# A change to a kernel

A Trainium2 kernel in raw Bass. Each change is traced through the code before it is run; then its result is given, and at the end why.

## The inputs

From the reference program:

~~~python
kernel_name = 'mk_seq_preln_d1_jaxref_r8_724a04'
_drawn_inputs = setup_inputs
def setup_inputs(seed: int=0):
    np.random.seed(seed)
    _w = jnp.asarray
    def _L0_attn_setup():
        import jax, jax.numpy as jnp
        import numpy as np
        B, S, D, H = (4, 1024, 128, 16)
        HD = D // H
        def elu_feature_map(x):
            return jax.nn.elu(x) + 1.0
        key = jax.random.key(seed)
        k1, k2, k3 = jax.random.split(key, 3)
        x = jax.random.normal(k1, (B, S, D), dtype=jnp.float32)
        w_qkv = jax.random.normal(k2, (3 * D, D), dtype=jnp.float32) * D ** (-0.5)
        w_out = jax.random.normal(k3, (D, D), dtype=jnp.float32) * D ** (-0.5)
        return {'x': x, 'w_qkv': w_qkv, 'w_out': w_out}
    _L0_attn_in = _L0_attn_setup()
    def _L0_ffn_setup():
        import jax, jax.numpy as jnp
        import numpy as np
        import math
        B, S, H, I, E = (4, 256, 128, 512, 8)
        TOP_K = 2
        CAPACITY_FACTOR = 1.25
        key = jax.random.key(seed)
        k1, k2, k3, k4, k5 = jax.random.split(key, 5)
        x = jax.random.normal(k1, (B, S, H), dtype=jnp.float32)
        W_router = jax.random.normal(k2, (E, H), dtype=jnp.float32) * (1.0 / math.sqrt(H))
        b_router = jnp.zeros((E,), dtype=jnp.float32)
        experts_inter = jax.random.normal(k3, (E, H, I), dtype=jnp.float32) * 0.02
        experts_out = jax.random.normal(k4, (E, I, H), dtype=jnp.float32) * 0.02
        return {'x': x, 'W_router': W_router, 'b_router': b_router, 'experts_inter': experts_inter, 'experts_out': experts_out}
    _L0_ffn_in = _L0_ffn_setup()
    _d = {'L0_attn_x': _L0_attn_in['x'], 'L0_attn_w_qkv': _L0_attn_in['w_qkv'], 'L0_attn_w_out': _L0_attn_in['w_out'], 'L0_ffn_W_router': _L0_ffn_in['W_router'], 'L0_ffn_b_router': _L0_ffn_in['b_router'], 'L0_ffn_experts_inter': _L0_ffn_in['experts_inter'], 'L0_ffn_experts_out': _L0_ffn_in['experts_out']}
    _x0 = _d['L0_attn_x']
    _d['L0_attn_x'] = jax.random.normal(jax.random.fold_in(jax.random.key(seed), 1), (8, 1024, 128), dtype=_x0.dtype)
    del _x0
    return _d
def setup_inputs(seed=0):
    import zlib
    import numpy as np
    out = dict(_drawn_inputs(seed))
    spreads = {'L0_ffn_b_router': (0.0, 0.8)}
    factors = {'L0_ffn_experts_inter': 2.682}
    for name, (base, spread) in spreads.items():
        noise = np.random.default_rng([zlib.crc32(name.encode()), seed]).standard_normal(out[name].shape)
        drawn = base * np.exp(spread * noise) if base else spread * noise
        out[name] = jnp.asarray(drawn.astype(out[name].dtype))
    for name, factor in factors.items():
        out[name] = (out[name] * factor).astype(out[name].dtype)
    return out
~~~

## The kernel

This version passes the check below. Parts that the changes do not touch are left out, as marked.

~~~python
from contextlib import ExitStack
import concourse.bass as bass
from concourse import mybir
F32 = mybir.dt.float32
F32R = mybir.dt.float32r
BF16 = mybir.dt.bfloat16
I32 = mybir.dt.int32
U32 = mybir.dt.uint32
ALU = mybir.AluOpType
ACT = mybir.ActivationFunctionType
AX = mybir.AxisListType
P = 128
HEADS = 16
TOP = 2
LN_EPS = 1e-5
NORM_MIN = 1e-6
ON_QUEUE = 16
# ... lines 18 to 31 left out
def wait(eng, sem, value, most=None):
    if isinstance(value, int):
        if most is not None:
            value = min(value, most)
        if value <= 0:
            return
    eng.wait_ge(sem, value)
class Chain:
    def __init__(self, eng, sem, per, first=0):
        self.eng, self.sem, self.per, self.first = eng, sem, per, first
    def begin(self, b):
        self.base, self.j = (b.n - self.first) * self.per, 0
# ... lines 44 to 48 left out
    def after(self, j):
        self.eng.wait_ge(self.sem, self.base + j)
# ... lines 51 to 54 left out
def moe_layer(nc, x, w_qkv, w_out, w_router, b_router, w_inter, w_exp_out, out):
    NB, S, D = x.shape
    E, _, I = w_inter.shape
    TILES = S // P
    CH = 2
    TC = TILES // CH
    HD = D // HEADS
    CAP = -(-NB * S * 5 // (E * 4))
    ET = CAP // P
    PAIR = 2
    NCH = ET // PAIR
    IB = I // P
    PAY = D + 2 * E
    ROWS = NB * S * TOP
    ON = D + HEADS
    AHEAD = 2
    CHUNKS = E * NCH
    KEPT = 16
    TURNS = 4
    READ_AT = 20
    GROUP = E // 2
    ORDER = [(m, e) for m in range(NCH - 2) for e in range(E)] + [
        (m, g + e) for g in (0, GROUP) for m in (NCH - 2, NCH - 1) for e in range(GROUP)]
    FIRST_AT = CHUNKS - GROUP
    FULL = TILES * TOP * 16
    EARLY = 4
    FIRST_SUMS = 4
    HALF = TILES // 2
    QUARTERS = [(0, t, t + TILES // FIRST_SUMS) for t in range(0, TILES, TILES // FIRST_SUMS)]
    HALVES = [(r, t, t + HALF) for r in range(1, NB - 2) for t in (0, HALF)]
    ENDS = [(NB - 2, 0, TILES), (NB - 1, 0, HALF), (NB - 1, HALF, TILES)]
    PIECES = QUARTERS + HALVES + ENDS
    LOADS = [(0, 0, TILES)] + HALVES + ENDS
    LOAD_OF = [0] * FIRST_SUMS + [1 + k for k in range(len(LOADS) - 1)]
    STORES = [(0, t, t + HALF, FIRST_SUMS) for t in (0, HALF)] + [
        (r, lo, hi, FIRST_SUMS + 1 + k) for k, (r, lo, hi) in enumerate(HALVES + ENDS)]
    WIDE = 8
    COLD = (2,)
    assert D == P and CAP % P == 0 and ET % PAIR == 0 and TC * P == 512
# ... lines 94 to 101 stand in the diff
    w2_v = w_exp_out.rearrange("e (c p) h -> e p c h", p=P)
    with ExitStack() as ctx:
        def sb(name, shape, dt=F32):
            return ctx.enter_context(nc.sbuf_tensor(name, shape, dt))
        def sem(name):
            return ctx.enter_context(nc.semaphore(name))
        bank = [ctx.enter_context(nc.psum_tensor(f"bank{i}", [P, 512], F32)) for i in range(8)]
        ident = sb("ident", [P, P])
        ident_bf = sb("ident_bf", [P, P], BF16)
        before = sb("before", [P, P], BF16)
        ones_bf = sb("ones_bf", [P, P], BF16)
        head_mask = sb("head_mask", [P, HEADS, HD])
# ... lines 114 to 120 left out
        pair_id = sb("pair_id", [P, NB, TILES])
        xs = sb("xs", [P, NB, TILES, PAY])
# ... lines 123 to 133 left out
        with nc.sbuf_tensor("ends", [P, NB], F32) as ends, \
                nc.sbuf_tensor("key", [P, NB], F32) as key, \
                nc.sbuf_tensor("rank", [P, NB], F32) as rank:
            pass
        total = sb("total", [P, 3, TILES])
        chosen = sb("chosen", [P, TOP, TILES, E])
        with nc.sbuf_tensor("lower", [P, NB, NB], F32) as lower:
            pass
# ... lines 142 to 144 left out
        with nc.sbuf_tensor("same", [P, NB, NB], F32) as same:
            pass
        over = sb("over", [P, TILES, E])
        place = sb("place", [P, TILES, E])
        with nc.sbuf_tensor("group", [P, NB, E], F32) as group, nc.sbuf_tensor("in_end", [P, NB, E], F32) as in_end:
            pass
        place_k = sb("place_k", [P, TOP, TILES, E])
        with nc.sbuf_tensor("turn_end", [P, TURNS, NB], I32) as turn_end, \
                nc.sbuf_tensor("turn_of", [P, NB], I32) as turn_of:
            pass
        mask_bf = sb("mask_bf", [P, TILES, E], BF16)
        seen = sb("seen", [P, NB + 1, E], BF16)
        choice = sb("choice", [P, TOP, TILES])
        spot = sb("spot", [P, NB, TOP, TILES], I32)
        limit = sb("limit", [P, NCH])
        needs = sb("needs", [P, NCH, E], I32)
# ... lines 161 to 166 stand in the diff
        with nc.sbuf_tensor("w_raw_t", [P, 4, P], F32) as w_raw_t:
            pass
        w2_hl = [sb(f"w2_{h}", [P, E, IB, D], F32R) for h in ("hi", "lo")]
        with nc.sbuf_tensor("x1t", [P, CH, 512], F32) as x1t:
            pass
        rt_hl = [sb(f"rt_{h}", [P, 2, PAIR * P], F32R) for h in ("hi", "lo")]
        with nc.sbuf_tensor("w_raw", [P, 4, P], F32) as w_raw:
            pass
        with nc.sbuf_tensor("short", [P, NCH, E, NB - 1], F32) as short, \
                nc.sbuf_tensor("late", [P, NCH, E], F32) as late, \
                nc.sbuf_tensor("not_full", [P, NB, E], F32) as not_full, \
                nc.sbuf_tensor("last_chunk", [P, NB, E], F32) as last_chunk, \
                nc.sbuf_tensor("last_of", [P, NB], F32) as last_of:
            pass
        yt = sb("yt", [P, 2, PAIR * P])
        with nc.sbuf_tensor("w1", [P, E, I], F32) as w1:
# ... lines 183 to 189 stand in the diff
                nc.sbuf_tensor("centre", [P, P], F32) as centre, \
                nc.sbuf_tensor("raise_bf", [1, P], BF16) as raise_bf:
            pass
        yo = sb("yo", [P, KEPT, PAIR, D])
        with nc.sbuf_tensor("picked", [P, TURNS + 1, NB, NB], F32) as picked, \
                nc.sbuf_tensor("reach", [P, NB, TURNS], F32) as reach, \
                nc.sbuf_tensor("sorted_f", [P, TURNS + 1, NB], F32) as sorted_f:
            pass
# ... lines 198 to 203 stand in the diff
        phik = sb("phik", [P, CH, 512])
        phiqt = sb("phiqt", [P, 2, CH, 512])
        on = sb("on", [P, CH, 512])
        ot = sb("ot", [P, CH, 512])
        w_out_in, wr_raw_in, wr_turned, wr_kept = (sem(s) for s in ("w_out_in", "wr_raw_in", "wr_turned", "wr_kept"))
        w_in, wr_in = sem("w_in"), sem("wr_in")
        x_in = [sem(f"x_in{u}") for u in range(2)]
        const_z, const_done, payload_ids = sem("const_z"), sem("const_done"), sem("payload_ids")
        x_first = sem("x_first")
        empty_set, empty_stored = sem("empty_set"), sem("empty_stored")
        ones_set = sem("ones_set")
        wr_summed, wr_centred = sem("wr_summed"), sem("wr_centred")
        w_turned, w_kept, w_lifted, w_set = sem("w_turned"), sem("w_kept"), sem("w_lifted"), sem("w_set")
        spread_chain, newton_chain, var_ready, log_ready, root_ready, ln_ready, xn_ready = (
            sem(s) for s in ("spread_chain", "newton_chain", "var_ready", "log_ready", "root_ready", "ln_ready",
                             "xn_ready"))
        half_normed = sem("half_normed")
        stats1_ready, stats2_ready = sem("stats1_ready"), sem("stats2_ready")
# ... lines 222 to 231 left out
        y_made, x1_ready = sem("y_made"), sem("x1_ready")
# ... lines 233 to 239 left out
        pos_made, spots_ready = sem("pos_made"), sem("spots_ready")
        sent = [sem(f"sent{b}") for b in range(NB - 1)]
        landed, limits_set, counts_made, needs_chain, needs_set, ends_chain, order_chain, order_set = (
            sem(s) for s in ("landed", "limits_set", "counts_made", "needs_chain", "needs_set", "ends_chain",
                             "order_chain", "order_set"))
        reach_chain = sem("reach_chain")
        rows_in = [sem(f"rows_in{e}") for e in range(E)]
        w1_in, centre_set = sem("w1_in"), sem("centre_set")
        w1_centred, w1_hi_ready, w1_lo_ready = sem("w1_centred"), sem("w1_hi_ready"), sem("w1_lo_ready")
        w2_in = [sem(f"w2_in{u}") for u in range(2)]
        w2_hi_ready, w2_lo_ready, r_turned, rt_hi_ready, rt_lo_ready = (
            sem(s) for s in ("w2_hi_ready", "w2_lo_ready", "r_turned", "rt_hi_ready", "rt_lo_ready"))
# ... lines 252 to 260 stand in the diff
            return b_o0 if c == 1 and isinstance(s.n, int) and s.n == 0 else b_k
        b_t = [b_t0, b_t1]
        GT0, KV0 = 160, 320
        POS0 = TILES * E
        def run(eng, step, first, last, loop):
            def doer(b, t, last_t):
                def do(work, k, *part, first=0):
                    if t - k >= first and last_t - k < NB:
                        work(b.shift(-k), *part)
                return do
            for t in range(first, loop[0]):
                step(doer(Seq.fixed(t), t, t), t)
# ... lines 273 to 278 left out
        def walk(rows, hidden, late, last):
            rows(0)
            for c in range(CHUNKS):
                if c + 1 < CHUNKS:
                    rows(c + 1)
# ... lines 284 to 295 left out
        need_last = stats[:, 0].rearrange("p a b -> p (a b)")[:, 0:CHUNKS].bitcast(I32)
        block = ctx.enter_context(nc.Block())
        @block.sync
        def _(sp):
            def load_x(b):
                wait(sp, x_in[b.u], b.half * ON_QUEUE)
                sp.dma_start(xs[:, b.n, :, 0:D], x_v[b.n]).then_inc(x_in[b.u], ON_QUEUE)
            sp.dma_start(xs[:, 0, 0:HALF, 0:D], x_v[0][:, 0:HALF]).then_inc(x_first, ON_QUEUE)
            sp.dma_start(xs[:, 0, HALF:TILES, 0:D], x_v[0][:, HALF:TILES]).then_inc(x_in[0], ON_QUEUE)
            sp.dma_start(w_raw[:, 0:3, :], w_qkv.rearrange("(c p) d -> p c d", p=P)).then_inc(w_in, ON_QUEUE)
            sp.dma_start(w_raw[:, 3, :], w_out).then_inc(w_out_in, ON_QUEUE)
            sp.dma_start(wr_raw[:], w_router).then_inc(wr_raw_in, ON_QUEUE)
            sp.dma_start(bias_e[:], b_router.rearrange("(a e) -> a e", a=1).to_broadcast([P, E])).then_inc(wr_in, ON_QUEUE)
            load_x(Seq.fixed(1))
            with sp.Fori(1, NB // 2) as i:
                for u in range(2):
                    load_x(Seq(i * 2 + u, u, i))
            sp.wait_ge(empty_set, 2)
            for e in range(E):
                sp.dma_start(blank_v[e], empty[:].rearrange("p t c -> p (t c)")).then_inc(empty_stored, ON_QUEUE)
            def load_w2(e):
                wait(sp, w2_lo_ready, e - 1)
                sp.dma_start(w2[:, e % 2], w2_v[e]).then_inc(w2_in[e % 2], ON_QUEUE)
            load_w2(0)
            load_w2(1)
            for e in range(E):
# ... lines 322 to 330 stand in the diff
                                               max_val=CHUNKS // TURNS * (PAIR * ON_QUEUE)) for k in range(TURNS)])
            def load_pairs(n):
                r, lo, hi = LOADS[n]
                if r == EARLY and lo == 0:
                    sp.wait_ge(h_made, CHUNKS * 2)
                if lo == 0:
                    for k in range(TURNS):
                        sp.wait_ge(shared[k], landings[r][k])
                sp.dma_start(pair(r)[:, :, lo:hi], shares_v[numbers[r]][:, :, lo:hi]).then_inc(pair_in[n], ON_QUEUE)
            numbers, landings = [], []
            sp.wait_ge(needs_set, 1)
            for c in range(CHUNKS):
                m, e = ORDER[c]
                wait(sp, yo_ready, c - E + 1)
                early = sp.value_load(needs[0:1, m, e:e + 1], min_val=1, max_val=NB - 1)
                latest = sp.value_load(need_last[0:1, m * E + e:m * E + e + 1], min_val=FULL, max_val=2 * FULL)
                sp.wait_ge(landed, early)
                sp.wait_ge(sent[0], latest)
                sp.dma_start(rows[:, c % E].rearrange("p t c -> p (t c)"), places_v[e, m]).then_inc(rows_in[c % E], ON_QUEUE)
                if 0 <= c - READ_AT < NB:
                    if c == READ_AT:
                        sp.wait_ge(order_set, 1)
                    read_turn(c - READ_AT)
            for n in range(len(LOADS)):
                load_pairs(n)
            sp.wait_ge(out_stored, len(STORES) * ON_QUEUE)
        @block.gpsimd
        def _(pool):
# ... lines 359 to 366 left out
            g.affine_select(out=ident[:], in_=ident[:], compare_op=ALU.not_equal, fill=1.0, base=0,
                            pattern=[[-1, P]], channel_multiplier=1).then_inc(const_done, 1)
            g.affine_select(out=before[:], in_=before[:], compare_op=ALU.is_gt, fill=0.0, base=0,
                            pattern=[[1, P]], channel_multiplier=-1).then_inc(const_done, 1)
            g.affine_select(out=head_mask[:], in_=head_mask[:], compare_op=ALU.is_ge, fill=0.0, base=0,
                            pattern=[[-HD, HEADS], [0, HD]], channel_multiplier=1).then_inc(const_z, 1)
            g.affine_select(out=head_sel[:], in_=head_sel[:], compare_op=ALU.is_ge, fill=0.0, base=0,
                            pattern=[[-HD, HEADS]], channel_multiplier=1).then_inc(const_z, 1)
            pool.wait_ge(const_z, 6)
            g.affine_select(out=head_mask[:], in_=head_mask[:], compare_op=ALU.is_ge, fill=0.0, base=HD - 1,
                            pattern=[[HD, HEADS], [0, HD]], channel_multiplier=-1).then_inc(const_done, 1)
            g.affine_select(out=head_sel[:], in_=head_sel[:], compare_op=ALU.is_ge, fill=0.0, base=HD - 1,
                            pattern=[[HD, HEADS]], channel_multiplier=-1).then_inc(const_done, 1)
            g.iota(number_e[:], pattern=[[0, TILES], [1, E]], base=0, channel_multiplier=0,
# ... lines 381 to 387 stand in the diff
            g.memset(empty[:], 0.0).then_inc(empty_set, 1)
            pool.wait_ge(empty_set, 1)
            g.memset(empty[:, :, D + E:PAY].bitcast(I32), ROWS).then_inc(empty_set, 1)
            pool.wait_ge(x_turned[0], 1)
            g.memset(zeros[:], 0.0).then_inc(zeros_set, 1)
            def arrived(b):
                pool.wait_ge(sent[b], FULL)
                pool.sem_inc(landed, 1)
            def keep_step(n, t):
                if t == 2 and n + 2 <= NB:
                    pool.wait_ge(y_made, (n + 2) * CH)
                elif t == 3 and n + 3 <= NB:
                    pool.wait_ge(g_made, n + 3)
                elif t == 4 and n + 3 <= NB:
                    pool.wait_ge(kv_made, n + 3)
                elif t == 4 and n + 2 == NB:
                    pool.wait_ge(x1_turned[1], NB)
                elif t == 5 and n + 3 <= NB:
                    pool.wait_ge(o_made, (n + 2) * CH + 1)
                elif t == 5 and n + 2 == NB:
                    pool.wait_ge(logits_made, NB)
                elif t == 6 and n + 4 <= NB:
                    pool.wait_ge(x_turned[0], n + 4)
                elif t == 7 and n + 4 <= NB:
                    pool.wait_ge(k_made, (n + 3) * CH + 1)
                elif t == 7 and n + 3 == NB:
                    pool.wait_ge(o_made, NB * CH)
                elif t == 7 and n + 2 == NB:
                    pool.wait_ge(pos_made, NB)
            def keep_head(t):
                if t == 2:
                    wait(pool, kv_made, 2)
                elif t == 3:
                    wait(pool, o_made, CH + 1)
                elif t == 4:
                    wait(pool, x_turned[0], 3)
                elif t == 5:
                    wait(pool, o_made, CH + 2)
                elif t == 6:
                    wait(pool, y_made, CH + 1)
                elif t == 7:
                    wait(pool, y_made, CH + 2)
            def send(b):
                for t in range(TILES):
                    if b.n == 0:
                        keep_head(t)
                    else:
                        keep_step(b.n, t)
                    for k in range(TOP):
                        if t == 0 and k == 0:
                            pool.wait_ge(empty_stored, E * ON_QUEUE)
                            pool.wait_ge(spots_ready, b.n + 1)
                            pool.sem_inc(pool_going, 1)
                        if t == TILES // 2 and k == 0 and b.n > 0:
                            arrived(b.n - 1)
                        g.indirect_dma_start(
                            out=places, out_offset=bass.IndirectOffsetOnAxis(ap=spot[:, b.n, k, t:t + 1], axis=0),
                            in_=xs[:, b.n, t, :], in_offset=None, bounds_check=E * CAP - 1,
# ... lines 446 to 452 stand in the diff
                pool.sem_inc(pool_going, 1)
                for k in range(PAIR):
                    g.indirect_dma_start(
                        out=shares,
                        out_offset=bass.IndirectOffsetOnAxis(ap=row_tokens[:, c % KEPT, k:k + 1], axis=0),
                        in_=yo[:, c % KEPT, k, :], in_offset=None, bounds_check=ROWS - 1,
                        oob_is_err=False).then_inc(shared[c % TURNS], ON_QUEUE)
            for k in range(TURNS):
                pool.wait_ge(shared[k], CHUNKS // TURNS * (PAIR * ON_QUEUE))
            pool.wait_ge(sent[0], 2 * FULL)
        @block.tensor
        def _(pe):
            mm, turn = nc.tensor.matmul, nc.tensor.transpose
            pe.wait_ge(const_done, 8)
            pe.wait_ge(w_in, ON_QUEUE)
            for c in range(4):
                if c == 3:
                    pe.wait_ge(w_out_in, ON_QUEUE)
                ins = turn(b_t0[:, c * P:(c + 1) * P], w_raw[:, c, :], ident[:])
            ins.then_inc(w_turned, 1)
            pe.wait_ge(wr_raw_in, ON_QUEUE)
# ... lines 474 to 530 left out
            def make_y(s, c):
# ... lines 532 to 534 left out
                else:
                    pe.wait_ge(x1_ready, s.n * CH + 1)
# ... lines 537 to 540 left out
            def turn_x1(s, c):
                pe.wait_ge(x1_ready, s.n * CH + (c + 1))
                wait(pe, ot_ready[c], s.n + 1)
                for k in range(TC):
                    ins = turn(b_t[c][:, k * P:(k + 1) * P], xs[:, s.n, c * TC + k, 0:D], ident[:])
                ins.then_inc(x1_turned[c], 1)
            def route(s, c):
                pe.wait_ge(x1t_ready[c], s.n + 1)
                if c == 0:
                    pe.wait_ge(x1_ready, s.n * CH + CH)
# ... lines 551 to 571 left out
            def centre_w1(e):
                if e == 0:
                    pe.wait_ge(w1_in, E * ON_QUEUE)
                    pe.wait_ge(centre_set, 1)
                    pe.wait_ge(phik_ready, NB * CH)
                elif e == 1:
# ... lines 578 to 620 left out
            def step(do, t):
# ... lines 622 to 636 left out
                elif 2 < t < NB:
# ... lines 638 to 683 left out
            def turn_rows(c):
                u, v = c % E, c % 2
                pe.wait_ge(rows_in[u], (c // E + 1) * ON_QUEUE)
                wait(pe, rt_lo_ready, c - 1)
                for k in range(PAIR):
                    ins = turn(bank[v][:, k * P:(k + 1) * P], rows[:, u, k, 0:D], ident[:])
                ins.then_inc(r_turned, 1)
            def hidden(c):
                e, v = ORDER[c][1], c % 2
# ... lines 693 to 698 left out
                for i in range(IB):
                    ins = products(bank[2 + 2 * v + i // 2][:, (i % 2) * 256:(i % 2) * 256 + PAIR * P],
# ... lines 701 to 703 left out
            def expert_out(c):
                e, v = ORDER[c][1], c % 2
# ... lines 706 to 710 left out
                wait(pe, yo_ready, c - 1)
                products(bank[6 + v][:, 0:PAIR * P],
                         [[w[:, e, i, :] for w in w2_hl] for i in range(IB)],
                         [[h[:, v, i, :] for h in hid_hl] for i in range(IB)]).then_inc(e_made, 1)
            def turn_y(c):
                v = c % 2
                pe.wait_ge(yt_ready, c + 1)
                for k in range(PAIR):
                    ins = turn(bank[6 + v][:, 256 + k * P:256 + (k + 1) * P], yt[:, v, k * P:(k + 1) * P], ident[:])
# ... lines 720 to 722 left out
        def _(act):
            f = nc.scalar.activation
            def first_norm(s, c):
# ... lines 726 to 728 left out
                elif isinstance(s.n, int) and s.n == 0:
# ... lines 730 to 733 left out
                for j in range(c * TC, (c + 1) * TC):
                    ins = f(xn[:, s.u, j, 0:D], xs[:, s.n, j, 0:D], ACT.Identity,
                            bias=ln[:, s.u, 9, TILES + j:TILES + j + 1], scale=ln[:, s.u, 8, TILES + j:TILES + j + 1])
# ... lines 737 to 760 left out
            def rough_root(s):
# ... lines 762 to 764 left out
                f(ln[:, s.u, 6, :], ln[:, s.u, 5, :], ACT.Exp, scale=-0.5).then_inc(root_ready, 1)
# ... lines 766 to 776 left out
            def w2_hi(e):
                act.wait_ge(w2_in[e % 2], (e // 2 + 1) * ON_QUEUE)
# ... lines 779 to 850 left out
            def split_rows(c):
                v = c % 2
                act.wait_ge(r_turned, c + 1)
                wait(act, h_made, c * 2 - 2)
                nc.scalar.copy(rt_hl[0][:, v, :], bank[v][:, 0:PAIR * P]).then_inc(rt_hi_ready, 1)
            def relu(c):
                v = c % 2
                for h in range(2):
                    act.wait_ge(h_made, c * 2 + h + 1)
                    if h == 0:
                        wait(act, e_made, c - 1)
                    f(hid_hl[0][:, v, 2 * h:2 * h + 2, :].rearrange("p i n -> p (i n)"), bank[2 + 2 * v + h][:],
                      ACT.Relu).then_inc(h_hi_ready, 1)
            def keep_yt(c):
                v = c % 2
# ... lines 866 to 871 stand in the diff
                    out_numbers.append(act.value_load(turn_of[0:1, c - READ_AT:c - READ_AT + 1], min_val=0, max_val=NB - 1))
            def store_out(n):
                r, lo, hi, sums = STORES[n]
                act.wait_ge(out_ready, sums)
                act.dma_start(out_v[out_numbers[r]][:, lo:hi], pair(r)[:, 0, lo:hi]).then_inc(out_stored, ON_QUEUE)
            out_numbers = []
            walk(split_rows, relu, keep_yt, lambda c: None)
            for n in range(len(STORES)):
                store_out(n)
        @block.vector
        def _(dve):
            v = nc.vector
# ... lines 884 to 893 left out
            def first_stats(*numbers):
                for s in map(Seq.fixed, numbers):
                    if s.n == 0:
                        dve.wait_ge(x_first, ON_QUEUE)
                    else:
                        dve.wait_ge(x_in[s.u], (s.half + 1) * ON_QUEUE)
                    for k in range(TILES):
                        if s.n == 0 and k == HALF:
                            dve.wait_ge(x_in[0], ON_QUEUE)
                        ins = v.bn_stats(stats[:, s.n, TILES + k, :], xs[:, s.n, k, 0:D])
                    ins.then_inc(stats1_ready, 1)
            def spread(s):
# ... lines 906 to 910 left out
                v.tensor_tensor(r[:, 3, :], st[:, :, 2], st[:, :, 5], ALU.add)
                halves = ch.tick(v.tensor_tensor(r[:, 1, :], st[:, :, 1], st[:, :, 4], ALU.subtract))
                v.tensor_tensor(r[:, 0, :], st[:, :, 1], st[:, :, 4], ALU.add)
                ch.after(halves)
                ch.link(v.tensor_tensor(r[:, 1, :], r[:, 1, :], r[:, 1, :], ALU.mult))
                ch.link(v.scalar_tensor_tensor(out=r[:, 3, :], in0=r[:, 1, :], scalar=D / 4.0, in1=r[:, 3, :],
                                               op0=ALU.mult, op1=ALU.add))
                ch.end()
                v.tensor_scalar(r[:, 4, :], r[:, 3, :], 1.0 / D, LN_EPS, ALU.mult, ALU.add).then_inc(var_ready, 1)
            def newton(s):
# ... lines 921 to 923 left out
                ch.link(v.tensor_tensor(r[:, 7, :], r[:, 6, :], r[:, 6, :], ALU.mult))
                ch.link(v.scalar_tensor_tensor(out=r[:, 7, :], in0=r[:, 7, :], scalar=-0.5, in1=r[:, 4, :],
                                               op0=ALU.mult, op1=ALU.mult))
                ch.link(v.scalar_tensor_tensor(out=r[:, 8, :], in0=r[:, 7, :], scalar=1.5, in1=r[:, 6, :],
                                               op0=ALU.add, op1=ALU.mult))
                ch.link(v.scalar_tensor_tensor(out=r[:, 9, :], in0=r[:, 0, :], scalar=-0.5, in1=r[:, 8, :],
                                               op0=ALU.mult, op1=ALU.mult))
                ch.end()
                v.tensor_scalar(r[:, 9, :], r[:, 9, :], LIFT, None, ALU.add).then_inc(ln_ready, 1)
# ... lines 933 to 942 left out
            def mask_kv(s):
                dve.wait_ge(kv_made, s.n + 1)
                wait(dve, o_made, s.n * CH)
                v.tensor_tensor(kvn[:, 0:D], b_g[:, KV0:KV0 + P], head_mask[:].rearrange("p h j -> p (h j)"),
                                ALU.mult)
                v.tensor_scalar(kvn[:, D:ON], head_sel[:], g_sb[:, D:D + 1], None, ALU.mult).then_inc(kvn_ready, 1)
            def normalise_o(s, c):
# ... lines 950 to 954 left out
                else:
                    ch.base, ch.j = s.n * ch.per, ch.per // 2
# ... lines 957 to 963 left out
                for h in range(2):
                    ch.after(floored[h])
                    inverse.append(ch.tick(v.reciprocal(rnrm[:, c, heads(h)], nrm[:, c, heads(h)])))
                for h in range(2):
# ... lines 968 to 970 left out
                    ins = v.tensor_tensor(
                        on[:, c, h * 256:(h + 1) * 256].rearrange("p (k h j) -> p k h j", k=2, j=HD),
                        src.rearrange("p k (h j) -> p k h j", j=HD), r.to_broadcast([P, 2, HEADS, HD]), ALU.mult)
                ins.then_inc(o_ready, 1)
            def residual(s, c):
                dve.wait_ge(y_made, s.n * CH + (c + 1))
                half = xs[:, s.n, c * TC:(c + 1) * TC, 0:D]
                v.tensor_tensor(half, b_y[:].rearrange("p (t d) -> p t d", d=D), half, ALU.add).then_inc(x1_ready, 1)
                dve.wait_ge(x1_ready, s.n * CH + (c + 1))
# ... lines 980 to 985 left out
            def wide(m):
                return m.rearrange("p (t a) -> p t a", a=1).to_broadcast([P, TILES, E])
            def choose(s):
# ... lines 989 to 992 left out
                v.tensor_tensor(logit[:], b_y[:, 0:TILES * WIDE * E].rearrange("p (t e) -> p t e", e=WIDE * E)[:, :, 0:E],
                                wide(ln[:, s.u, 8, 0:TILES]), ALU.mult).then_inc(logits_kept, 1)
                dve.wait_ge(logits_kept, s.n + 1)
                ch.link(v.tensor_tensor(logit[:], logit[:], bcast_e(bias_e), ALU.add))
# ... lines 997 to 1001 left out
                for k in range(TILES):
                    ins = v.max_index(top_idx[:, k, :], top_val[:, k, :], logit[:, k, :])
                ch.link(ins)
                ch.link(v.tensor_tensor(
                    chosen[:], number_e[:].rearrange("p (a t) e -> p a t e", a=1).to_broadcast([P, TOP, TILES, E]),
                    top_idx[:, :, 0:TOP].rearrange("p t (k a) -> p k t a", a=1).to_broadcast([P, TOP, TILES, E]),
                    ALU.is_equal))
                ch.end()
                v.tensor_tensor(either[:], chosen[:, 0], chosen[:, 1], ALU.add)
            def weigh(s):
                dve.wait_ge(exps, s.n + 1)
                weight, number = xs[:, s.n, :, D:D + E], xs[:, s.n, :, D + E:PAY].bitcast(I32)
# ... lines 1014 to 1020 stand in the diff
                ch.link(v.tensor_tensor(total[:, 2, :], total[:, 1, :], ln[:, s.u, 8, 0:TILES], ALU.mult))
                v.tensor_tensor(weight, expo[:], wide(total[:, 2, :]), ALU.mult)
                wait(dve, pos_made, s.n)
                v.scalar_tensor_tensor(out=mask_bf[:], in0=expo[:], scalar=0.0, in1=either[:],
                                       op0=ALU.is_gt, op1=ALU.mult).then_inc(mask_ready, 1)
                dve.wait_ge(mask_ready, s.n + 1)
                ch.link(v.scalar_tensor_tensor(out=base_m[:], in0=mask_bf[:], scalar=-FAR, in1=base_e[:],
                                               op0=ALU.mult, op1=ALU.add))
                ch.end()
            def find_places(s):
                dve.wait_ge(pos_made, s.n + 1)
# ... lines 1032 to 1034 left out
                ch.tick(v.tensor_scalar(over[:], pos, float(CAP), FAR, ALU.is_ge, ALU.mult))
                v.tensor_tensor(place[:], pos, base_m[:], ALU.add).then_inc(places_read, 1)
                dve.wait_ge(places_read, s.n + 1)
                moved = ch.tick(v.tensor_tensor(place[:], place[:], over[:], ALU.add))
                v.tensor_reduce(taken[:], mask_bf[:].rearrange("p t e -> p e t"), AX.X, ALU.add)
                ch.after(moved)
                ch.link(v.tensor_tensor(
                    place_k[:].rearrange("p k t e -> p k (t e)"), chosen[:].rearrange("p k t e -> p k (t e)"),
                    place[:].rearrange("p (a t) e -> p a (t e)", a=1).to_broadcast([P, TOP, TILES * E]), ALU.mult))
                v.tensor_tensor(seen[:, s.n + 1], seen[:, s.n], taken[:], ALU.add)
                ch.link(v.tensor_reduce(choice[:], place_k[:], AX.X, ALU.add))
                ch.end()
                v.tensor_copy(spot[:, s.n], choice[:]).then_inc(spots_ready, 1)
            def keep_weights():
# ... lines 1049 to 1052 left out
                v.tensor_scalar(centre[:], ident[:], -1.0 / D, None, ALU.add).then_inc(centre_set, 1)
# ... lines 1054 to 1060 left out
            def half_norm():
                dve.wait_ge(ln_ready, 1)
                for j in range(TC, TILES):
                    ins = v.tensor_scalar(xn[:, 0, j, 0:D], xs[:, 0, j, 0:D], ln[:, 0, 8, TILES + j:TILES + j + 1],
                                          ln[:, 0, 9, TILES + j:TILES + j + 1], ALU.mult, ALU.add)
                ins.then_inc(half_normed, 1)
            def centre_router():
                dve.wait_ge(wr_in, ON_QUEUE)
                dve.wait_ge(payload_ids, 1)
                dve.wait_ge(wr_summed, 1)
                v.scalar_tensor_tensor(out=wr_t[:], in0=b_y[:, 0:E], scalar=-1.0 / D, in1=wr_raw_t[:],
                                       op0=ALU.mult, op1=ALU.add).then_inc(wr_centred, 1)
# ... lines 1073 to 1106 left out
            def low(out, x, hi):
                return v.tensor_tensor(out, x, hi.bitcast(F32), ALU.subtract)
# ... lines 1109 to 1114 left out
            def find_needs():
                dve.wait_ge(limits_set, 1)
                dve.wait_ge(counts_made, 1)
                v.tensor_tensor(
                    short[:], b_g[:, 0:(NB - 1) * E].rearrange("p (a b e) -> p a e b", a=1, e=E).to_broadcast([P, NCH, E, NB - 1]),
                    limit[:].rearrange("p (m a b) -> p m a b", a=1, b=1).to_broadcast([P, NCH, E, NB - 1]),
                    ALU.is_lt).then_inc(needs_chain, 1)
                dve.wait_ge(needs_chain, 1)
                v.tensor_reduce(late[:], short[:], AX.X, ALU.add).then_inc(needs_chain, 1)
                dve.wait_ge(needs_chain, 2)
                v.tensor_scalar(needs[:], late[:], 1.0, float(NB - 1), ALU.add, ALU.min)
                v.tensor_scalar(late[:], late[:], float(NB - 2), float(3 - NB), ALU.max, ALU.add).then_inc(needs_chain, 1)
                dve.wait_ge(needs_chain, 3)
                v.tensor_scalar(need_last, late[:].rearrange("p m e -> p (m e)"), float(FULL), None,
                                ALU.mult).then_inc(needs_set, 1)
            def find_ends():
                v.memset(last_chunk[:, NB - 1], 1.0)
                v.tensor_reduce(last_chunk[:, 0:NB - 1], short[:].rearrange("p m e b -> p b e m"), AX.X,
                                ALU.add).then_inc(ends_chain, 1)
                v.memset(not_full[:, 0], 1.0)
                v.tensor_scalar(group[:], number_e[:], float(GROUP), float(GROUP), ALU.is_ge, ALU.mult)
                v.tensor_copy(not_full[:, 1:NB], short[:, NCH - 1].rearrange("p e b -> p b e"))
                dve.wait_ge(ends_chain, 1)
                v.tensor_scalar(last_chunk[:], last_chunk[:], 1.0, -float(E), ALU.max, ALU.mult).then_inc(ends_chain, 1)
                dve.wait_ge(ends_chain, 2)
                v.tensor_scalar(in_end[:], last_chunk[:], float(-E), float(-GROUP), ALU.is_ge, ALU.mult)
                v.scalar_tensor_tensor(out=group[:], in0=last_chunk[:], scalar=float(-2 * E), in1=group[:],
                                       op0=ALU.is_ge, op1=ALU.mult).then_inc(ends_chain, 1)
                dve.wait_ge(ends_chain, 3)
                v.scalar_tensor_tensor(out=last_chunk[:], in0=last_chunk[:], scalar=float(CHUNKS + 1),
                                       in1=number_e[:], op0=ALU.add, op1=ALU.add)
                v.tensor_tensor(group[:], group[:], in_end[:], ALU.add).then_inc(ends_chain, 1)
                dve.wait_ge(ends_chain, 4)
                v.tensor_tensor(last_chunk[:], last_chunk[:], group[:], ALU.add).then_inc(ends_chain, 1)
                dve.wait_ge(ends_chain, 5)
                v.tensor_tensor(last_chunk[:], last_chunk[:], not_full[:], ALU.mult).then_inc(ends_chain, 1)
# ... lines 1151 to 1156 left out
                v.scalar_tensor_tensor(out=reach[:], in0=turn_number, scalar=1.0, in1=reach[:], op0=ALU.add,
# ... lines 1158 to 1161 left out
                v.scalar_tensor_tensor(out=reach[:], in0=reach[:], scalar=float(TURNS - 1), in1=turn_number, op0=ALU.add,
                                       op1=ALU.subtract).then_inc(reach_chain, 1)
                dve.wait_ge(ends_chain, 8)
                v.scalar_tensor_tensor(out=key[:], in0=ends[:], scalar=float(NB), in1=number_e[:, 0, :],
                                       op0=ALU.mult, op1=ALU.add).then_inc(order_chain, 1)
            def rank_sequences():
                dve.wait_ge(order_chain, 1)
                v.tensor_tensor(lower[:], key[:].rearrange("p (a b) -> p a b", a=1).to_broadcast([P, NB, NB]),
                                key[:].rearrange("p (b a) -> p b a", a=1).to_broadcast([P, NB, NB]),
                                ALU.is_lt).then_inc(order_chain, 1)
                dve.wait_ge(order_chain, 2)
                v.tensor_reduce(rank[:], lower[:], AX.X, ALU.add).then_inc(order_chain, 1)
# ... lines 1174 to 1176 left out
            def sort_sequences():
                dve.wait_ge(order_chain, 4)
                dve.wait_ge(reach_chain, 3)
                v.tensor_tensor(picked[:, 0:TURNS],
                                same[:].rearrange("p (a r) b -> p a r b", a=1).to_broadcast([P, TURNS, NB, NB]),
                                reach[:].rearrange("p b (k a) -> p k a b", a=1).to_broadcast([P, TURNS, NB, NB]), ALU.mult)
                v.tensor_tensor(picked[:, TURNS], same[:], number_e[:], ALU.mult).then_inc(order_chain, 1)
                dve.wait_ge(order_chain, 5)
                v.tensor_reduce(sorted_f[:], picked[:], AX.X, ALU.add).then_inc(order_chain, 1)
                dve.wait_ge(order_chain, 6)
                v.tensor_scalar(turn_end[:], sorted_f[:, 0:TURNS], float(PAIR * ON_QUEUE // TURNS), None, ALU.mult)
                v.tensor_copy(turn_of[:], sorted_f[:, TURNS]).then_inc(order_set, 1)
            def add_shares(n):
# ... lines 1190 to 1197 stand in the diff
                    find_needs()
                do(mask_kv, 1)
                if t == NB:
                    w1_lo(0)
                do(choose, 2, first=1)
                if t == NB:
                    w1_lo(1)
                do(weigh, 2, first=1)
                if t == NB:
                    w1_lo(2)
                if t == NB + 1:
                    w1_lo(6)
# ... lines 1210 to 1218 left out
                do(normalise_o, 1, 1)
                if t == NB:
                    w1_lo(4)
                w2_lo(t - 2)
                do(residual, 1, 0)
                if t == NB:
                    w1_lo(5)
                do(phi_q, 0, 0)
                do(phi_k, 0, 1)
                do(residual, 1, 1)
                do(spread, 1, first=-AHEAD)
                do(newton, 1, first=-AHEAD)
# ... lines 1231 to 1237 stand in the diff
            def split_rows(c):
# ... lines 1239 to 1244 stand in the diff
                    find_ends()
                for h in range(2):
                    dve.wait_ge(h_hi_ready, c * 2 + h + 1)
                    hi, lo = (x[:, w, 2 * h:2 * h + 2, :].rearrange("p i n -> p (i n)") for x in hid_hl)
                    v.scalar_tensor_tensor(out=lo, in0=bank[2 + 2 * w + h][:], scalar=0.0, in1=hi.bitcast(F32),
                                           op0=ALU.max, op1=ALU.subtract).then_inc(h_lo_ready, 1)
            def weigh_out(c):
# ... lines 1252 to 1273 stand in the diff
            for n in range(FIRST_SUMS, len(PIECES)):
                add_shares(n)
_INS = ["L0_attn_x", "L0_attn_w_qkv", "L0_attn_w_out", "L0_ffn_W_router", "L0_ffn_b_router",
        "L0_ffn_experts_inter", "L0_ffn_experts_out"]
_OUTS = [((8, 1024, 128), "float32")]
def kernel(**inputs):
    import numpy as _np
    import concourse.bacc as _bacc
    from concourse import mybir as _mybir
    from concourse.bass_utils import run_bass_kernel_spmd as _run
    nc = _bacc.Bacc("TRN2", target_bir_lowering=False, num_devices=1)
    arrays, args = {}, []
    for name in _INS:
        a = _np.ascontiguousarray(inputs[name])
        arrays[f"in_{name}_dram"] = a
        args.append(nc.dram_tensor(f"in_{name}_dram", a.shape, _mybir.dt.from_np(a.dtype), kind="ExternalInput").ap())
    for i, (shape, dtype) in enumerate(_OUTS):
        dt = _mybir.dt.from_np(_np.dtype(dtype))
        args.append(nc.dram_tensor(f"out_{i}_dram", shape, dt, kind="ExternalOutput").ap())
# ... lines 1293 to 1296 left out
~~~

## The check

Each version is built for the chip and then run in the instruction-level simulator with its race detector on. The run must end, and the outputs must be finite and agree with the reference within bounds. A version can fail by a data race, a semaphore race, a deadlock, NaN or inf, wrong values, a read of memory that it has not written, or a refusal by the build. The simulator fills memory that was never written with NaN and refuses most reads of bytes that still belong to an earlier tile. The race detector takes semaphore waits and drains, with what follows from them, as order. Queue order serves between TensorE's matmuls and transposes, except in the row-tile case below; on another engine it does not order a compute instruction's write after an earlier compute instruction's read, whatever the distance. It also counts as data races, when nothing orders them, two engines on one PSUM bank and 32-partition quadrant, reads included; two matmuls from different row tiles of one tiling mode into one bank and quadrant; and two Pool instructions in which different Q7 cores both read or both write the same 16 partitions, the cores being counted from each operand's start partition. A wait on an engine's compute instruction covers its earlier compute instructions. Most reads of SBUF or PSUM bytes last written under another tensor's name are refused, padding included.

## Change 1, to the kernel above

~~~diff
--- before.py
+++ after.py
@@ -94,8 +94,7 @@
     x_v = x.rearrange("b (p t) d -> b p t d", p=P)
     out_v = out.rearrange("b (p t) d -> b p t d", p=P)
     shares = nc.dram_tensor("shares", [ROWS, D], F32).ap()
-    zeros_v = shares.rearrange("(b p t) d -> b p (t d)", b=NB, p=P)
-    shares_v = shares.rearrange("(b p k t) d -> b p k t d", b=NB, p=P, k=TOP)
+    shares_v = shares.rearrange("(k b p t) d -> b p k t d", b=NB, p=P, k=TOP)
     places = nc.dram_tensor("places", [E * CAP, PAY], F32).ap()
     blank_v = places.rearrange("(e p t) c -> e p (t c)", e=E, p=P)
     places_v = places.rearrange("(e m p t) c -> e m p (t c)", e=E, m=NCH, p=P)
@@ -161,6 +160,7 @@
         rows = sb("rows", [P, E, PAIR, PAY])
         w2 = sb("w2", [P, 2, IB, D])
         row_tokens = sb("row_tokens", [P, KEPT, PAIR], I32)
+        flags = sb("flags", [P, E, PAIR])
         with nc.sbuf_tensor("pair_late", [P, NB - EARLY, TOP, TILES, D], F32) as pair_late:
             pass
         w1_hl = [sb(f"w1_{h}", [P, E, I], F32R) for h in ("hi", "lo")]
@@ -183,7 +183,7 @@
             pass
         hid_hl = [sb(f"hid_{h}", [P, 2, IB, PAIR * P], F32R) for h in ("hi", "lo")]
         with nc.sbuf_tensor("empty", [P, ET, PAY], F32) as empty, \
-                nc.sbuf_tensor("zeros", [P, TILES * TOP * D], F32) as zeros, \
+                nc.sbuf_tensor("zeros", [P, TILES, D], F32) as zeros, \
                 nc.sbuf_tensor("wr_raw", [E, P], F32) as wr_raw, \
                 nc.sbuf_tensor("wr_raw_t", [P, E], F32) as wr_raw_t, \
                 nc.sbuf_tensor("ones_f", [P, P], F32) as ones_f, \
@@ -198,6 +198,8 @@
         with nc.sbuf_tensor("pair_early", [P, EARLY, TOP, TILES, D], F32) as pair_early:
             pass
         xn = sb("xn", [P, 2, TILES, D + 1])
+        with nc.sbuf_tensor("x1f", [P, 2, PAIR, D], F32) as x1f:
+            pass
         xt = sb("xt", [P, CH, 512])
         kx = sb("kx", [P, CH, 512])
         qx = sb("qx", [P, CH, 512])
@@ -252,9 +254,10 @@
         h_made, h_hi_ready, h_lo_ready, e_made, yt_ready, y_turned, yo_ready = (
             sem(s) for s in ("h_made", "h_hi_ready", "h_lo_ready", "e_made", "yt_ready", "y_turned", "yo_ready"))
         shared = [sem(f"shared{r}") for r in range(TURNS)]
-        zeros_set, zeros_stored = sem("zeros_set"), sem("zeros_stored")
+        zeros_set, rows_filled = sem("zeros_set"), sem("rows_filled")
+        flags_set, x1_flagged = sem("flags_set"), sem("x1_flagged")
         pair_in = [sem(f"pair_in{n}") for n in range(len(LOADS))]
-        pair_summed, out_ready, out_stored = sem("pair_summed"), sem("out_ready"), sem("out_stored")
+        out_ready, out_stored = sem("out_ready"), sem("out_stored")
         b_t0, b_t1, b_k, b_q, b_g, b_o0, b_o1, b_y = bank
         o_bank = [b_o0, b_o1]
         def k_bank(s, c):
@@ -322,9 +325,15 @@
                 sp.dma_start(w1[:, e], w_inter[e]).then_inc(w1_in, ON_QUEUE)
             sp.wait_ge(zeros_set, 1)
             for b in range(NB):
-                sp.dma_start(zeros_v[b], zeros[:]).then_inc(zeros_stored, ON_QUEUE)
+                sp.dma_start(shares_v[b][:, 1], zeros[:]).then_inc(rows_filled, ON_QUEUE)
+            def store_x1(b):
+                sp.wait_ge(x1_ready, (b + 1) * CH)
+                sp.dma_start(shares_v[b][:, 0], xs[:, b, :, 0:D]).then_inc(rows_filled, ON_QUEUE)
             for e in range(2, E):
                 load_w2(e)
+                store_x1(e - 2)
+            for b in range(E - 2, NB):
+                store_x1(b)
             def read_turn(r):
                 numbers.append(sp.value_load(turn_of[0:1, r:r + 1], min_val=0, max_val=NB - 1))
                 landings.append([sp.value_load(turn_end[0:1, k, r:r + 1], min_val=PAIR * ON_QUEUE,
@@ -381,7 +390,7 @@
                    allow_small_or_imprecise_dtypes=True).then_inc(const_done, 1)
             g.iota(base_e[:], pattern=[[0, TILES], [CAP, E]], base=int(FAR), channel_multiplier=0,
                    allow_small_or_imprecise_dtypes=True).then_inc(const_done, 1)
-            g.iota(pair_id[:], pattern=[[TOP * S, NB], [1, TILES]], base=0, channel_multiplier=TOP * TILES,
+            g.iota(pair_id[:], pattern=[[S, NB], [1, TILES]], base=0, channel_multiplier=TILES,
                    allow_small_or_imprecise_dtypes=True).then_inc(payload_ids, 1)
             g.iota(limit[:], pattern=[[PAIR * P, NCH]], base=PAIR * P, channel_multiplier=0,
                    allow_small_or_imprecise_dtypes=True).then_inc(limits_set, 1)
@@ -446,7 +455,7 @@
                             oob_is_err=False).then_inc(sent[b.n % (NB - 1)], ON_QUEUE)
             for n in range(NB):
                 send(Seq.fixed(n))
-            pool.wait_ge(zeros_stored, NB * ON_QUEUE)
+            pool.wait_ge(rows_filled, NB * TOP * ON_QUEUE)
             for c in range(CHUNKS):
                 wait(pool, shared[c % TURNS], c // TURNS * (PAIR * ON_QUEUE))
                 pool.wait_ge(yo_ready, c + 1)
@@ -866,6 +875,11 @@
                 act.wait_ge(e_made, c + 1)
                 wait(act, y_turned, c - 1)
                 nc.scalar.copy(yt[:, v, :], bank[6 + v][:, 0:PAIR * P]).then_inc(yt_ready, 1)
+                act.wait_ge(flags_set, c + 1)
+                wait(act, yo_ready, c - 1)
+                for k in range(PAIR):
+                    ins = f(x1f[:, v, k, :], rows[:, c % E, k, 0:D], ACT.Copy, scale=flags[:, c % E, k:k + 1])
+                ins.then_inc(x1_flagged, 1)
                 if 0 <= c - READ_AT < NB:
                     if c == READ_AT:
                         act.wait_ge(order_set, 1)
@@ -1014,7 +1028,7 @@
                 ch = weigh_links
                 ch.begin(s)
                 summed = ch.tick(v.tensor_reduce(total[:, 0, :], expo[:], AX.X, ALU.add))
-                v.scalar_tensor_tensor(out=number, in0=chosen[:, 1], scalar=float(TILES), in1=wide(pair_id[:, s.n, :]),
+                v.scalar_tensor_tensor(out=number, in0=chosen[:, 1], scalar=float(NB * S), in1=wide(pair_id[:, s.n, :]),
                                        op0=ALU.mult, op1=ALU.add)
                 ch.after(summed)
                 ch.link(v.reciprocal(total[:, 1, :], total[:, 0, :]))
@@ -1190,8 +1204,6 @@
                 r, lo, hi = PIECES[n]
                 dve.wait_ge(pair_in[LOAD_OF[n]], ON_QUEUE)
                 total_x = pair(r)[:, 0, lo:hi]
-                v.tensor_tensor(total_x, xs[:, sum_numbers[r], lo:hi, 0:D], total_x, ALU.add).then_inc(pair_summed, 1)
-                dve.wait_ge(pair_summed, n + 1)
                 v.tensor_tensor(total_x, total_x, pair(r)[:, 1, lo:hi], ALU.add).then_inc(out_ready, 1)
             def step(do, t):
                 if t == NB + 1:
@@ -1231,7 +1243,6 @@
                 if t == NB + 1:
                     w1_lo(7)
                 do(phi_q, 0, 1)
-            sum_numbers = []
             dve.wait_ge(ones_set, 1)
             head()
             run(dve, step, 2, NB + 1, (NB + 2, NB + 2))
@@ -1239,6 +1250,9 @@
                 w = c % 2
                 dve.wait_ge(rt_hi_ready, c + 1)
                 low(rt_hl[1][:, w, :], bank[w][:, 0:PAIR * P], rt_hl[0][:, w, :]).then_inc(rt_lo_ready, 1)
+                e, u = ORDER[c][1], c % E
+                v.tensor_scalar(flags[:, u, :], rows[:, u, :, D + E + e:D + E + e + 1].rearrange("p t a -> p (t a)").bitcast(I32),
+                                float(NB * S), None, ALU.is_lt).then_inc(flags_set, 1)
             def relu(c):
                 w = c % 2
                 if c == 0:
@@ -1252,22 +1266,20 @@
                 e, u, w, r = ORDER[c][1], c % E, c % 2, c % KEPT
                 if c == 0:
                     dve.wait_ge(empty_stored, E * ON_QUEUE)
-                    dve.wait_ge(zeros_stored, NB * ON_QUEUE)
+                    dve.wait_ge(rows_filled, NB * TOP * ON_QUEUE)
                 wait(dve, shared[c % TURNS], ((c - KEPT) // TURNS + 1) * (PAIR * ON_QUEUE))
                 dve.wait_ge(y_turned, c + 1)
+                dve.wait_ge(x1_flagged, c + 1)
                 v.tensor_copy(row_tokens[:, r], rows[:, u, :, D + E + e:D + E + e + 1].rearrange("p t a -> p (t a)").bitcast(I32))
                 for k in range(PAIR):
-                    ins = v.tensor_scalar(yo[:, r, k, :], bank[6 + w][:, 256 + k * P:256 + (k + 1) * P],
-                                          rows[:, u, k, D + e:D + e + 1], None, ALU.mult)
+                    ins = v.scalar_tensor_tensor(out=yo[:, r, k, :], in0=bank[6 + w][:, 256 + k * P:256 + (k + 1) * P],
+                                                 scalar=rows[:, u, k, D + e:D + e + 1], in1=x1f[:, w, k, :],
+                                                 op0=ALU.mult, op1=ALU.add)
                 ins.then_inc(yo_ready, 1)
                 if c == 2:
                     rank_sequences()
                 elif c == 4:
                     sort_sequences()
-                elif 0 <= c - READ_AT < NB:
-                    if c == READ_AT:
-                        dve.wait_ge(order_set, 1)
-                    sum_numbers.append(dve.value_load(turn_of[0:1, c - READ_AT:c - READ_AT + 1], min_val=0, max_val=NB - 1))
                 elif FIRST_AT <= c < FIRST_AT + FIRST_SUMS:
                     add_shares(c - FIRST_AT)
             walk(split_rows, relu, lambda c: None, weigh_out)
~~~

### Trace

1. The hunks in order.
- `shares_v` becomes `(k b p t)`; `zeros_v` goes.
- New `flags` [P,8,2].
- `zeros` shrinks to [P,8,128].
- New `x1f` [P,2,2,128], scoped between `xn` and `xt`.
- Semaphores `rows_filled`, `flags_set` and `x1_flagged` arrive; `zeros_stored` and `pair_summed` go.
- SP stores zeros to the k=1 half and x1 to the k=0 half of `shares`.
- `pair_id` strides change.
- Pool waits on `rows_filled`.
- ACT writes `x1f` from `rows` and `flags`.
- `number` uses the scalar `NB * S`.
- `add_shares` loses its `xs` addition.
- DVE makes `flags`, adds `x1f` in `weigh_out`, and drops `sum_numbers`.

2. Do the row numbers match the new layout? NB=8, S=1024, TILES=8, ROWS=16384. `pair_id` is b·1024 + p·8 + t, and `number` adds 8192 for the second choice. `(k b p t)` gives row k·8192 + b·1024 + p·8 + t, the same. An empty place holds 16384, which `bounds_check=ROWS - 1` drops. Its flag is 16384 < 8192 = 0. The numbers are below 2^24, so the fp32 compare on DVE is exact, as the Trainium skill's Vector engine page has it. This agrees.

3. Is the sum still x1 + two shares? A first-choice row gets w·y + x1·1, and a second-choice row gets w·y. A dropped pair keeps the filled value: x1 for k=0, zero for k=1. `rows[..., 0:D]` is x1, since `xs` is sent after `residual` writes it in place. `add_shares` adds the two halves, so the arithmetic holds.

4. `store_x1(b)` waits `x1_ready >= (b+1)*2`. Can it stall the `w2` loads? For e=2, `load_w2(2)` needs `w2_lo_ready` 1 (DVE step 2), then the store needs sequence 0 (in `head`, before the steps). For e=7, `load_w2(7)` needs 6 splits (the split e=5 runs at step 7), with the store of sequence 5 behind it (step 6). Sequences 6 and 7 follow, at steps 7 and 8. No cycle appears. The store reads columns 0:D, while `weigh` writes D and above. `rows_filled` totals 8 + 8 increments of 16 = 256 = NB·TOP·16, so the waits are for the full count.

5. `zeros` shrinking moves `wr_raw`, `wr_raw_t`, `ones_f`, `centre` and `raise_bf` down by 4096 bytes. The group was about 15.5 KiB and is now about 11.4 KiB, still under `yo` (16384 bytes). Every member shifts under its own name, and `weigh_out` still waits `empty_stored` and the fills before chunk 0. The source shape [P,8,128] equals `shares_v[b][:, 1]`. Closed on the printed lines.

6. Flags and rows hazards. DVE writes `flags[c%8]` after `rt_hi_ready >= c+1`, which implies the rows landed and were turned. ACT waits `flags_set >= c+1`. The next use of the slot, c+8, follows DVE's own `x1_flagged >= c+1` in `weigh_out(c)`. SP's reload of `rows` waits `yo_ready >= c-7`, and that increment follows ACT's reading. Closed.

7. `x1f` between ACT and DVE: slot v=c%2, 1024 bytes each. ACT at c=2 waits `yo_ready >= 1`, at c=39 `>= 38`, so slot c-2 has been consumed. DVE waits `x1_flagged >= c+1`. The `walk` body is partly left out, but no printed wait asks for a later chunk. Operands: ACT reads SBUF with a per-partition scale; DVE takes one PSUM and one SBUF tensor, within the PSUM page's limit of one PSUM tensor input.

8. Who else owns the bytes of `x1f`? Its scope closes at once, so `xt` starts on the same address. `xt` is finished once PE has reached the chunk's `e_made`, which ACT awaits. But the earlier scope `pair_early` [P,4,2,8,128] also closed, just before `xn`. It is 4·8192 = 32768 bytes from the start of `xn`. `xn` takes 2·8·129·4 = 8256 bytes. `x1f` therefore covers offsets 8256 to 10304 of `pair_early`. With 8192 bytes per sequence, slot r=0 ends at 8192, inside `xn`; slot r=1 runs from 8192 to 16384 and contains all of `x1f`. The body of `pair` is left out; the names, the sizes NB-EARLY and EARLY, and the `r == EARLY` wait on `h_made` (guarding `pair_late` over `w1_hl`) place r=0..3 in `pair_early`.

9. When is slot 1 loaded? `LOADS` has (0,0,8), (1,0,4), (1,4,8). SP leaves the chunk loop after the c=39 read, which waits `yo_ready >= 39-8+1 = 32`, so up to eight chunks can remain, 32 to 39. Then `load_pairs(1)` runs. Its only printed wait is `shared[k] >= landings[1][k]`; `r == EARLY` does not apply. The half load writes offsets 8192 to 10240 for k=0, covering 1984 of the 2048 bytes of `x1f`.

10. Does `landings[1]` wait for the last chunk? CAP=1280, NCH=5, CHUNKS=40. Sequences fill places in order, about 256 pairs per expert per sequence, so the second sequence normally ends near m=1 or 2, c below 24. `turn_end` counts only the chunks up to that end. Even `add_shares` is begun at `FIRST_AT = 36`, showing loads are meant to run while chunks are in flight. So the r=1 DMA can write `x1f` while ACT writes it and DVE reads it for c = 33 to 39. For c=39: ACT's write waits `e_made`, `flags_set` and `yo_ready >= 38`; none of these involves `pair_in[1]`, and SP waits nothing about `x1_flagged`. The DMA and these accesses are unordered both ways.

11. Before the change, the bytes under `pair_early` belonged to attention buffers that were dead by then, so the early loads were safe. `x1f` makes them live through the chunk walk. The removal of `pair_summed` and `sum_numbers` itself leaves `add_shares` with `pair_in`, sufficient for its two reads.

12. Forecast: the arithmetic, counts and handshakes hold, but the load of sorted sequence 1 overlaps `x1f` without order. Wrong sums or a refused read under another tensor's name could follow from the same overlap. The unordered pair itself is present on every schedule and is expected to be reported first, as a data race.

Verdict before the run: it fails with a data race (chance of passing: 6 in 100).

### Result

The version failed with a data race.

~~~text
RaceCondition: Single-core race (core 0)
WRITE(pair_early) without proper synchronization with prior op READ(x1f) which is DVE instruction #990, but this WRITE is only synchronized with DVE instructions through #984. The current op is SDMA packets on HWDGE queue of SP (qSPDynamicHW) engines 0,1,2,3,4,5,6,7,8,9,10,11,12,13,14,15 (#94 on engine 0).
Prior Instruction I-7709 : DVE TensorScalarPtr out=[dt.float32@yo_set:[[4096, 128], [1, 128]]] in=[dt.float32@bank6_set+256:[[512, 128], [1, 128]], dt.float32@rows_set+132:[[2304, 128], [1, 1]], dt.float32@x1f_set:[[512, 128], [1, 128]]] op0=AluOpType.mult reverse0=False op1=AluOpType.add reverse1=False apply_transpose=False is_tensor_scalar_addr=False is_scalar_tensor_tensor=True is_tensor_tensor_scan=False negate_second_output=False 
Current Instruction I-1403 :  SP DMACopy out=[dt.float32@pair_early_set+2048:[[8192, 128], [1024, 2], [1, 512]], R64[SP_bcreg0_lo:SP_bcreg0_hi]] in=[dt.float32@shares_set:R[SP_tmp_1401][[1024, 128], [1048576, 2], [1, 512]], R64[SP_bcreg0_lo:SP_bcreg0_hi]] queue=qSPDynamicHW mode=Copy oob_is_err=True cce_op=AluOpType.bypass single_packet=False ant_dge_precooked=True  update:S[pair_in1]+=16
~~~

## Trying a fix

Steps 8 to 10 found it: pair_early+2048 with pair_in1 is the first half load of slot 1, and DVE #990 reads x1f in weigh_out, unordered past #984. The repair needs disjoint bytes: on starts at 32832, past the 32768 of pair_early, and is dead before the first x1f write.

~~~diff
--- before.py
+++ after.py
@@ -199,6 +199,4 @@
             pass
         xn = sb("xn", [P, 2, TILES, D + 1])
-        with nc.sbuf_tensor("x1f", [P, 2, PAIR, D], F32) as x1f:
-            pass
         xt = sb("xt", [P, CH, 512])
         kx = sb("kx", [P, CH, 512])
@@ -206,4 +204,6 @@
         phik = sb("phik", [P, CH, 512])
         phiqt = sb("phiqt", [P, 2, CH, 512])
+        with nc.sbuf_tensor("x1f", [P, 2, PAIR, D], F32) as x1f:
+            pass
         on = sb("on", [P, CH, 512])
         ot = sb("ot", [P, CH, 512])
~~~

x1f takes 2048 of the 4096 bytes of on, so the space total stays and pair_early cannot reach it. ACT's first write follows e_made, which covers PE's earlier turns of on and, through PE's waits, DVE's writes. The chunk handshakes stay as traced. The remaining risk is a left-out late use of on, or a second fault behind the first in the new fills or the final loads; both look unlikely. Chance of passing: 88 in 100.

The patched version passed the check.

The run confirms that with `x1f` over `on` no race, refused read or wrong value remains; it was not run on a chip. This cures the fault by separating the bytes, adds no wait and gives up no part of the change. That `on` is dead before the first `x1f` write rested on left-out PE lines, though the run bears it out. Placing `x1f` just before `ot` would also clear `pair_early`. The try's "The repair needs disjoint bytes" is too strong: a wait of SP for `yo_ready >= CHUNKS` before `load_pairs(1)` would also order that load after every chunk's accesses to `x1f` (not run).

## Why change 1 failed

The check's rule decides the case: a DMA write must be ordered by semaphore waits or drains, or what follows from them, after an engine's earlier read of the same bytes. A chip is exposed to the same fault: the Trainium skill's architecture overview calls unsynchronised concurrent access a real hazard, so x1 terms or loaded shares could be overwritten (not run).

The trace in hindsight. The forecast of a data race was right. Steps 8 and 9 decided it: the overlap, the load (1,0,4), and the wait of 32 that leaves chunks 32 to 39.

Step 10 is false in "for c = 33 to 39": `yo_ready >= 32` covers chunks 0 to 31, so the range is 32 to 39, as step 9 has it. The reported read has `rows_set+132`, slot 0 and e=4, which in `ORDER` is chunk 32. Step 5's "Every member shifts" is false too: `empty` and the start of `zeros` stay where they were, and only the members after `zeros` move. That does not change its conclusion.

Step 10's "c below 24" rests on an average of 256 pairs per expert, a guess under the spread router bias. Step 8 inferred the left-out body of `pair`, and step 7 left part of `walk` open. The message names `pair_early` at slot 1 and bears out step 8. The patched version leaves the flag, row number and `rows_filled` lines untouched and passes, so what steps 2 to 7 left open did not fail the check there.

To carry over. When a scratch tensor is added among buffers that reuse a closed scope's bytes, add up its offset against every tensor sharing those bytes, and check that wherever two tensors share bytes and one access writes, waits or drains, or what follows from them, order the one access after the other.
